# A change to a kernel

A Trainium2 kernel in raw Bass. Each change is traced through the code before it is run; then its result is given, and at the end why.

## The inputs

From the reference program:

~~~python
kernel_name = 'mk_adaln_ffn_d1_seqx_r8_1971d6'
~~~

The reference program's inputs, by name, type and shape:

~~~text
x: float32 [32, 128, 128]
fside_BxS_0: float32 [32, 128]
itok_BxSxS_0_4: int32 [32, 128, 128]
fside_BxSxS_0: float32 [32, 128, 128]
cond_2048: float32 [32, 256]
mask_BxS_ff1: float32 [32, 128]
mask_BxS_ff0: float32 [32, 128]
L0_cond_init_mem: float32 [1, 128]
L0_cond_w_qin: float32 [128, 128]
L0_cond_b_qin: float32 [128]
L0_cond_w_pl: float32 [128, 128]
L0_cond_b_pl: float32 [128]
L0_cond_w_pc: float32 [128, 128]
L0_cond_b_pc: float32 [128]
L0_cond_w_q: float32 [128, 384]
L0_cond_b_q: float32 [128]
L0_cond_w_k: float32 [128, 384]
L0_cond_b_k: float32 [128]
L0_cond_w_v: float32 [128, 384]
L0_cond_b_v: float32 [128]
L0_cond_w_pk: float32 [128, 128]
L0_cond_b_pk: float32 [128]
L0_cond_w_pv: float32 [128, 128]
L0_cond_b_pv: float32 [128]
L0_cond_w_mu: float32 [128, 256]
L0_cond_b_mu: float32 [128]
L0_cond_w_cb: float32 [128, 256]
L0_cond_b_cb: float32 [128]
L0_ffn_in_proj_w: float32 [384, 128]
L0_ffn_in_proj_b: float32 [384]
L0_ffn_out_proj_w: float32 [128, 128]
L0_ffn_out_proj_b: float32 [128]
L0_ffn_ln1_g: float32 [128]
L0_ffn_ln1_b: float32 [128]
L0_ffn_ln2_g: float32 [128]
L0_ffn_ln2_b: float32 [128]
L0_ffn_w_group: float32 [128, 4]
L0_ffn_b_group: float32 [4]
L0_ffn_w_expert: float32 [4, 128, 2]
L0_ffn_b_expert: float32 [4, 2]
L0_ffn_w1: float32 [8, 128, 256]
L0_ffn_b1: float32 [8, 256]
L0_ffn_w2: float32 [8, 256, 128]
L0_ffn_b2: float32 [8, 128]
~~~

## The kernel

This version passes the check below. Parts that the changes do not touch are left out, as marked.

~~~python
from contextlib import ExitStack
import numpy as np
import concourse.bass as bass
from concourse import mybir
F32 = mybir.dt.float32
BF16 = mybir.dt.bfloat16
I32 = mybir.dt.int32
ALU = mybir.AluOpType
ACT = mybir.ActivationFunctionType
AX_X = mybir.AxisListType.X
B, N, D = 32, 128, 128
TOK = B * N
GB = 4
G = B // GB
GT = GB * N
T_ITER = 4
TYPES = 4
ALPHA = 0.2
BIG = float(2.0 ** 53)
NPART = 3
QK = 2 * TYPES
GROUPS_E, EXPERTS, FF = 4, 8, 256
LOGITS = GROUPS_E + EXPERTS
WCOLS = {}
def _columns():
    at = 0
# ... lines 27 to 40 left out
HEADS = 16
HD = D // HEADS
VW = HD + 1
STRIP = 32
# ... lines 45 to 50 stand in the diff
SLOTS = TILES
COUNTED = 6
FIRST = -((EXPERTS * (N - 1) - COUNTED * GT) // N)
# ... lines 54 to 58 left out
EPS = 1e-5
# ... lines 60 to 67 stand in the diff
    return at
NC = _constants()
WORK = 17024
def shape_constants():
    c = np.zeros((128, NC), np.float32)
# ... lines 73 to 89 stand in the diff
    at["iota"][:] = np.arange(EXPERTS) - EXPERTS
    at["base"][:] = np.arange(EXPERTS) * REGION
    at["half"][:] = -0.5
    at["before"][:] = np.triu(np.ones((128, 128)), 1)
# ... lines 94 to 99 left out
def build(nc, x, xT, adj, mask, weights, rowvecs, consts, ids, w1, w2, b2, out):
    sorted_rows = nc.dram_tensor("sorted_rows", (DUMMY + N, ROW), F32, kind="Internal").ap()
    with ExitStack() as ctx:
        def sb(name, shape, dt=F32):
            return ctx.enter_context(nc.sbuf_tensor(name, shape, dt))
        def sem(name):
            return ctx.enter_context(nc.semaphore(name))
        x_t = sb("x_t", [128, TOK])
        ctx_t = sb("ctx_t", [128, TOK])
# ... lines 109 to 111 left out
        ident_h = sb("ident_h", [128, 128], BF16)
# ... lines 113 to 143 left out
        w_v = A(128, 2, GB, 2, D + QK)
        ck_w2 = A(128, T_ITER * B, TYPES)
        bk_w2 = A(128, T_ITER * B * TYPES)
# ... lines 147 to 149 left out
        w_x = A(128, B, D + TYPES + T_ITER * TYPES)
# ... lines 151 to 153 left out
        logit = A(128, GB, N)
        leaky = A(128, GB, N)
        expo = A(128, GB, N)
        prob = A(128, GB, N)
# ... lines 158 to 165 stand in the diff
        elu_e = sb("elu_e", [128, B])
        elu_s = sb("elu_s", [128, B])
        cmd = sb("cmd", [128, T_ITER, B])
        ck = sb("ck", [128, T_ITER * B])
        cv = sb("cv", [128, T_ITER, B])
        bq_w1 = sb("bq_w1", [128, TYPES])
        query_fold = sb("query_fold", [128, 3, TYPES])
# ... lines 173 to 180 stand in the diff
        inv = sb("inv", [128, GB])
        xc_s = Bf(128, 4, GT)
        v_a = Bf(128, 2, GB, VROW)
        nmp = Bf(128, 2, PER_R, N, dt=BF16)
# ... lines 185 to 239 left out
        turn = sb("turn", [128, EXPERTS])
# ... lines 241 to 270 left out
        def W(name, c=0, n=D):
            a = WCOLS[name][0] + c * D
            return w[:, a:a + n]
        def bias(name):
            a = WCOLS["bias"][0] + BIAS[name]
            return w[:, a:a + 1]
        def C(name):
            a, b = CCOLS[name]
            return cst[:, a:b]
# ... lines 280 to 282 left out
        def bank(name, shape, dt=F32):
            return ctx.enter_context(nc.psum_tensor(name, shape, dt))
# ... lines 285 to 296 stand in the diff
        ON = SC[:, 3, 0:N]
        Y0, Y1 = ST[:, 0, :], ST[:, 1, :]
        HB = ST[:, 2, 0:D + LOGITS]
        XT = [SC[:, 2, 0:D], SC[:, 1, 0:D]]
        HT = [ST[:, 0, 0:FF], SC[:, 0, 0:FF]]
        YB = [ST[:, 3, 0:D], SC[:, 3, 0:D]]
# ... lines 303 to 307 left out
        (z_chain, cmd_mm, cmd_ready, ck_mm, cv_mm, ck_ready,
         cv_ready, ckw2_ready, bkw2_ready, bqw1_ready, fold_mm, fold_ready, qfold_mm, kbias_mm,
         kbias_ready, qbias_mm, qbias_ready, consts_ready, wx_ready, wv_const) = (sem(n) for n in (
             "z_chain", "cmd_mm", "cmd_ready",
             "ck_mm", "cv_mm", "ck_ready", "cv_ready", "ckw2_ready", "bkw2_ready", "bqw1_ready", "fold_mm",
             "fold_ready", "qfold_mm", "kbias_mm", "kbias_ready", "qbias_mm", "qbias_ready",
             "consts_ready", "wx_ready", "wv_const"))
# ... lines 315 to 324 stand in the diff
        def S(name):
            if name not in sems:
                sems[name] = sem(name)
            return sems[name]
        STEPS = T_ITER * G
# ... lines 330 to 340 left out
        LAST = 6
# ... lines 342 to 351 stand in the diff
            eng.wait_ge(vx_mm, pair + 1)
            bs = slice(2 * pair, 2 * pair + 2)
            vb = V[:, 2 * (pair % 2):2 * (pair % 2) + 2, :]
            copy(vx[:, bs, :], vb[:, :, 0:D])
            copy(qkx[:, bs, :, 0:TYPES], vb[:, :, D:D + TYPES].unsqueeze(2).broadcast_to([128, 2, T_ITER, TYPES]))
            copy(qkx[:, bs, :, TYPES:QK], vb[:, :, D + TYPES:D + TYPES * (1 + T_ITER)]
                 .rearrange("p b (t i) -> p b t i", i=TYPES)).then_inc(read, 1)
        block = ctx.enter_context(nc.Block())
        @block.sync
        def _(sp):
# ... lines 362 to 365 left out
            sp.dma_start(x_t[:, :], xT).then_inc(in_x, 16)
# ... lines 367 to 413 left out
            for r in range(4):
# ... lines 415 to 420 stand in the diff
            pool.tensor_copy(w_x[:, :, D:D + TYPES],
                             query_fold[:, 0, :].unsqueeze(1).broadcast_to([128, B, TYPES])).then_inc(wx_ready, 1)
            for t in range(T_ITER):
# ... lines 424 to 429 left out
            def key_columns(t, g):
                pool.tensor_copy(w_v[:, g % 2, :, :, D + TYPES:D + QK],
                                 key_fold[:, 1:3, bass.ds(t, 1), g * GB:(g + 1) * GB, :]
                                 .rearrange("p c t b i -> p (t b) c i")).then_inc(wv_ready, 1)
# ... lines 434 to 436 left out
            for g in range(G):
                pool.wait_ge(vx_act, g + 1)
                pool.wait_ge(vx_dve, g + 1)
# ... lines 440 to 459 stand in the diff
            pool.memset(nmp[:, :, :, :], 0.0).then_inc(S("va_zero"), 1)
            pool.wait_ge(S("va_zero"), 1)
            for par in range(2):
                ones = v_a[:, par, :, 0:HEADS * VW].rearrange("p b (h c) -> p b h c", c=VW)[:, :, :, HD]
                pool.memset(ones, 1.0).then_inc(S("va_ones"), 1)
# ... lines 465 to 468 left out
                pool.tensor_tensor(rstd[:, :], ve[:, :], C("half"), ALU.pow).then_inc(S("rstd_ready"), 1)
            def rows_x1(p):
                pool.wait_ge(S("xn_ready"), p + 1)
                bc = lambda n: R(n).unsqueeze(1).broadcast_to([128, GB, D])
                row = rows[:, p % 2, :, :]
# ... lines 474 to 572 left out
        def _(pe):
            flat = "p a n -> p (a n)"
            pe.wait_ge(in_w, 16)
            pe.matmul(U[:, 0:B], W("qin"), w[:, WCOLS["fside"][0]:WCOLS["fside"][1]], start=True, stop=True)\
# ... lines 577 to 592 stand in the diff
                mm = pe.matmul(U[:, TYPES * c:TYPES * (c + 1)], W("wq", c),
                               w[:, WCOLS["w1t"][0]:WCOLS["w1t"][1]], start=True, stop=True)
            mm.then_inc(qfold_mm, 1)
# ... lines 596 to 604 stand in the diff
                if g >= 2:
                    pe.wait_ge(pl_done, g - 1)
                pe.matmul(TB[g % 2][:, :, :].rearrange(flat), W("pl"), x_t[:, g * GT:(g + 1) * GT],
                          start=True, stop=True).then_inc(pl_mm, 1)
            pe.wait_ge(wx_ready, 1 + T_ITER)
            pe.wait_ge(wv_const, 4)
            for b in range(B):
                if b % 2 == 0 and b >= GB:
                    pe.wait_ge(vx_act if b % GB == 0 else vx_dve, b // GB)
                mm = pe.matmul(V[:, b % GB, 0:D + TYPES * (1 + T_ITER)], x_t[:, b * N:(b + 1) * N], w_x[:, b, :],
# ... lines 615 to 737 stand in the diff
                    .then_inc(S("cond_mm"), 1)
            def query(g, out):
                pe.wait_ge(S("cond_ready"), g + 1)
                pe.matmul(out, W("wi", 0), xc_s[:, g % 4, :], start=True, stop=True).then_inc(S("query_mm"), 1)
            def key(g, out):
                pe.wait_ge(S("cond_ready"), g + 1)
                pe.matmul(out, W("wi", 1), xc_s[:, g % 4, :], start=True, stop=True).then_inc(S("key_mm"), 1)
            def value(g, out):
                for b in range(GB):
                    mm = pe.matmul(out[:, b * N:(b + 1) * N], xc_s[:, g % 4, b * N:(b + 1) * N], W("wi", 2),
                                   start=True, stop=True)
                mm.then_inc(S("value_mm"), 1)
            def scores(v):
                g, b = divmod(v, GB)
                if b == 0:
# ... lines 753 to 760 stand in the diff
                                   k_m[at, g % 2, :, b * N:(b + 1) * N], start=True, stop=True)
                    if r % 2:
                        mm.then_inc(S("s_mm"), 1)
            def turned_scores(v):
# ... lines 765 to 773 left out
                for r in range(ROWS_R):
                    at = slice(STRIP * r, STRIP * (r + 1))
                    mm = pe.matmul(ST[:, r, :], ones_h[at, :], rhs_m[at, v % 2, :], start=False, stop=True)
                    if r % 2:
                        mm.then_inc(S("st_mm"), 1)
            def turn_tops(v):
                pe.wait_ge(S("parts_chain"), 4 * (v + 1))
                for i in range(PER_R):
                    mm = pe.transpose(MT[:, i * N:(i + 1) * N], nmp[:, v % 2, i, :], ident_h[:, :])
# ... lines 783 to 942 left out
            for k in range(SLOTS + LAST - 1):
# ... lines 944 to 961 left out
                if 0 <= t < SLOTS:
# ... lines 963 to 971 left out
                    for f in range(2):
                        mm = pe.matmul(HT[t % 2][:, f * N:(f + 1) * N], w1_r[:, t % 4, f * 128:(f + 1) * 128],
                                       xt_s[:, t % 2, :], start=True, stop=True)
                    mm.then_inc(S("ht_mm"), 1)
                if k < SLOTS:
# ... lines 977 to 984 left out
# ... lines 985 to 991 stand in the diff
# ... lines 992 to 996 left out
            dve.tensor_scalar(q_base[:, :], elu_s[:, :], -1.0, None, ALU.add).then_inc(z_chain, 1)
# ... lines 998 to 1005 left out
            dve.tensor_copy(ident_h[:, :], C("ident")).then_inc(consts_ready, 1)
# ... lines 1007 to 1020 left out
            for i in range(TYPES):
                dve.tensor_scalar(penalty[:, :, i, :], adjs, float(i + 1), -BIG, ALU.not_equal, ALU.mult)\
                    .then_inc(pen_done, 1)
# ... lines 1024 to 1032 stand in the diff
            for pair in range(1, B // 2, 2):
                vx_out(dve.tensor_copy, dve, vx_dve, pair)
            def pl_times_pc(s, g):
                dve.wait_ge(pc_done, s + 1)
                dve.scalar_tensor_tensor(plpc[:, g % 2, :], PC[:, :], bias("pc"), pl_t[:, g * GT:(g + 1) * GT],
                                         ALU.add, ALU.mult).then_inc(plpc_done, 1)
# ... lines 1039 to 1050 left out
            def score_columns(s, t, g):
                dve.wait_ge(v_done, s + 1)
                dve.tensor_tensor(qk[:, :, :], V[:, :, D:D + QK],
# ... lines 1054 to 1146 stand in the diff
                dst = v_a[:, g % 2, :, 0:HEADS * VW].rearrange("p b (h c) -> p b h c", c=VW)
                for b in range(GB):
                    op = dve.tensor_tensor(dst[:, b, :, 0:HD],
                                           src[:, b * N:(b + 1) * N].rearrange("p (h c) -> p h c", c=HD),
                                           R("iv").rearrange("p (h c) -> p h c", c=HD), ALU.add)
                op.then_inc(S("value_ready"), 1)
# ... lines 1153 to 1199 left out
                dve.scalar_tensor_tensor(C("gdir"), Y1[:, 0:LOGITS], -1.0 / D, gsum[:, 0, :], ALU.mult, ALU.add)\
# ... lines 1201 to 1204 left out
                dve.tensor_scalar(gsum[:, 0, :], C("gdir"), bias("bo"), None, ALU.mult).then_inc(S("gate_consts"), 1)
# ... lines 1206 to 1234 left out
            def route(p, links):
                bc = lambda ap, n: ap.unsqueeze(2).broadcast_to([128, GB, n])
                per_batch = lambda ap, n: ap.unsqueeze(1).broadcast_to([128, GB, n])
                for n in links:
# ... lines 1239 to 1248 left out
                        op = dve.scalar_tensor_tensor(pick[:, :, :], dg[:, :, :], 0.0, per_batch(C("pref"), 4),
                                                      ALU.is_equal, ALU.mult)
# ... lines 1251 to 1268 left out
                        op = dve.tensor_tensor(oh_h[:, :, :], per_batch(C("iota"), EXPERTS), bc(ev[:, :], EXPERTS),
                                               ALU.is_equal)
# ... lines 1271 to 1290 left out
                    elif n == 21:
                        op = dve.tensor_reduce(slot[:, :], rk2[:, :, :], AX_X, ALU.add)
                    else:
                        op = dve.tensor_copy(slot_i[:, p % 2, :], slot[:, :])
# ... lines 1295 to 1301 stand in the diff
            dve.memset(cs_h[:, :], 0.0).then_inc(S("cs_zero"), 1)
# ... lines 1303 to 1345 left out
                then(dve.tensor_tensor(pad_at[:, :], cnt[:, :], C("base"), ALU.add))
# ... lines 1347 to 1457 left out
        def _(act):
            act.wait_ge(z_chain, 3)
            act.activation(elu_e[:, :], elu_n[:, :], ACT.Exp).then_inc(z_chain, 1)
# ... lines 1461 to 1473 stand in the diff
                    .then_inc(fold_ready if c < 2 else msg_evac, 1)
            act.wait_ge(qfold_mm, 1)
            act.activation(query_fold[:, :, :].rearrange("p c i -> p (c i)"), U[:, 0:3 * TYPES], ACT.Copy)\
                .then_inc(S("u_out"), 1)
            for g in range(G):
                act.wait_ge(pl_mm, g + 1)
                act.activation(pl_t[:, g * GT:(g + 1) * GT], TB[g % 2][:, :, :].rearrange("p a n -> p (a n)"),
                               ACT.Identity, bias=bias("pl")).then_inc(pl_done, 1)
            for pair in range(0, B // 2, 2):
                vx_out(act.copy, act, vx_act, pair)
            def probabilities_out(s):
                act.wait_ge(pt_done, s + 1)
                act.activation(prob_t[:, :, :], PT[:, :, :], ACT.Copy).then_inc(pt_evac, 1)
            def message_out(s, t, g):
                act.wait_ge(msg_done, s + 1)
                for b in range(GB):
                    scale = cv[:, bass.ds(t, 1), g * GB + b:g * GB + b + 1].rearrange("p t b -> p (t b)")
                    op = act.activation(msg_s[:, b * N:(b + 1) * N], M[:, b, :], ACT.Copy, scale=scale)
                op.then_inc(msg_evac, 1)
# ... lines 1493 to 1503 stand in the diff
                    act.wait_ge(pt_done, s)
# ... lines 1505 to 1518 stand in the diff
                    act.activation(ctx_t[:, g * GT:(g + 1) * GT], U[:, :], ACT.Identity, bias=bias("mu"))\
                        .then_inc(S("u_out"), 1)
                else:
                    act.wait_ge(ctx_done, G + s)
# ... lines 1523 to 1550 stand in the diff
            def query_out(g, src):
                act.wait_ge(S("query_mm"), g + 1)
                act.activation(q_s[:, g % 2, :], src, ACT.Identity, scale=float(HD) ** -0.5, bias=iq_s[:, :])\
                    .then_inc(S("query_ready"), 1)
            def key_out(g, src):
                act.wait_ge(S("key_mm"), g + 1)
                act.activation(k_s[:, g % 2, :], src, ACT.Identity, bias=bias("ik")).then_inc(S("key_ready"), 1)
            def mask_queries(g):
                act.wait_ge(S("query_ready"), g + 1)
# ... lines 1560 to 1691 left out
    qt, bqt, wes = a["fside_BxSxS_0"], a["mask_BxS_ff0"], a["cond_2048"]
# ... lines 1693 to 1724 left out
~~~

## The check

Each version is built for the chip and then run in the instruction-level simulator with its race detector on. The run must end, and the outputs must be finite and agree with the reference within bounds. A version can fail by a data race, a semaphore race, a deadlock, NaN or inf, wrong values, a read of memory that it has not written, or a refusal by the build. The simulator fills memory that was never written with NaN and refuses most reads of bytes that still belong to an earlier tile.

## Change 1, to the kernel above

~~~diff
--- before.py
+++ after.py
@@ -45,6 +45,7 @@
 ROWS_R = D // STRIP
 PER_R = HEADS // ROWS_R
 VROW = 192
+VPITCH = 176
 REGION = TOK + N
 ROW = 260
 TILES = TOK // N + EXPERTS - 1
@@ -60,8 +61,7 @@
 CCOLS = {}
 def _constants():
     at = 0
-    for name, n in (("ident", 128), ("gdir", LOGITS), ("ones", 128), ("kmask", 4), ("qind", 4), ("isq", 4), ("isk", 4),
-                    ("hmask", PER_R), ("pref", 4), ("iota", 8), ("base", 8), ("half", 4), ("before", 128),
+    for name, n in (("ident", 128), ("gdir", LOGITS), ("ones", 128), ("hmask", PER_R), ("pref", 4), ("iota", 8), ("base", 8), ("half", 4), ("before", 128),
                     ("start", 32), ("upto", 64), ("tile", 40), ("less", NPART - 1)):
         CCOLS[name] = (at, at + n)
         at += n
@@ -73,17 +73,6 @@
     at = {n: c[:, a:b] for n, (a, b) in CCOLS.items()}
     at["ident"][:] = np.eye(128)
     at["ones"][:] = 1.0
-    for row in range(128):
-        b, r = divmod(row, 32)
-        part, j = divmod(r, QK)
-        if part >= NPART:
-            continue
-        if j < TYPES:
-            at["qind"][row, j] = 1.0
-            at["isq"][row, b] = 1.0
-        else:
-            at["kmask"][row, j - TYPES] = 1.0
-            at["isk"][row, b] = 1.0
     for p in range(128):
         at["hmask"][p, p // HD % PER_R] = 1.0
     at["pref"][:] = np.arange(GROUPS_E, 0, -1)
@@ -158,8 +147,8 @@
         prob_t = A(128, GB, N)
         msg_s = A(128, GT)
         ctx_raw = A(128, GT)
-        t_rhs = sb("t_rhs", [128, TYPES, N], BF16)
-        t_lhs = sb("t_lhs", [128, GB, N], BF16)
+        spread = sb("spread", [128, 1 + TYPES, GB, STRIP], BF16)
+        turned = sb("turned", [128, 1 + TYPES, N], BF16)
         q_base = sb("q_base", [128, B])
         elu_z = sb("elu_z", [128, B])
         elu_n = sb("elu_n", [128, B])
@@ -173,8 +162,7 @@
         qbias = sb("qbias", [128, TYPES])
         qk = sb("qk", [128, GB, QK])
         res1 = sb("res1", [128, GB, QK])
-        parts = sb("parts", [128, GB, 32], BF16)
-        sel_s = sb("sel_s", [128, N], BF16)
+        parts = sb("parts", [128, GB, NPART, QK], BF16)
         neg_top = sb("neg_top", [128, GB])
         shift = sb("shift", [128, GB])
         total = sb("total", [128, GB])
@@ -285,12 +273,14 @@
         SC = bank("SC", [128, ROWS_R, GT])
         ST = bank("ST", [128, ROWS_R, GT])
         four = lambda ap: ap.rearrange("p (a n) -> p a n", a=4)
-        T0, T1 = four(SC[:, 0, :]), four(SC[:, 1, :])
-        V = SC[:, 2:4, :].rearrange("p r (a c) -> p (r a) c", c=256)
-        PC, PT, M, U = ST[:, 0, :], four(ST[:, 1, :]), four(ST[:, 2, :]), ST[:, 3, :]
-        TB = [T0, T1]
-        SEL = PT[:, 0, 0:N // 2].bitcast(BF16)
-        X0, X1 = SC[:, 2, :], SC[:, 3, :]
+        TB = [four(SC[:, b, :]) for b in range(GB)]
+        wide_v = ST[:, 0:2, :].rearrange("p r c -> p (r c)")
+        V = wide_v[:, 0:GB * VPITCH].rearrange("p (a c) -> p a c", c=VPITCH)
+        SEL = wide_v[:, GB * VPITCH:2 * GT].bitcast(BF16)
+        PT = M = four(ST[:, 2, :])
+        PC = U = ST[:, 3, :]
+        M0, PT0, PC0 = four(SC[:, 2, :]), four(SC[:, 3, :]), ST[:, 2, :]
+        X0, X1 = ST[:, 0, :], ST[:, 1, :]
         OT = SC[:, 0, :]
         OQ = SC[:, 1, :]
         MT = SC[:, 2, 0:GT // 2].bitcast(BF16)
@@ -315,10 +305,10 @@
         pl_mm, pl_done, vx_mm, vx_act, vx_dve, pen_done = (sem(n) for n in (
             "pl_mm", "pl_done", "vx_mm", "vx_act", "vx_dve", "pen_done"))
         (pc_done, plpc_done, wv_ready, v_done, qk_done, hi_done, res1_done, mid_done, parts_done,
-         v_evac, sel_done, sel_copied, ops_done, t_done, red_done, top_done, shift_done, leaky_done, exp_done,
+         v_evac, sel_done, sel_copied, placed, t_done, red_done, top_done, shift_done, leaky_done, exp_done,
          inv_done, prob_done, pt_done, pt_evac, msg_done, msg_evac, mu_done, ctx_done) = (sem(n) for n in (
              "pc_done", "plpc_done", "wv_ready", "v_done", "qk_done", "hi_done", "res1_done", "mid_done",
-             "parts_done", "v_evac", "sel_done", "sel_copied", "ops_done", "t_done", "red_done",
+             "parts_done", "v_evac", "sel_done", "sel_copied", "placed", "t_done", "red_done",
              "top_done", "shift_done", "leaky_done", "exp_done", "inv_done", "prob_done", "pt_done",
              "pt_evac", "msg_done", "msg_evac", "mu_done", "ctx_done"))
         sems = {}
@@ -342,10 +332,11 @@
         def rounds(eng, step):
             with eng.Fori(0, T_ITER - 1) as t:
                 for g in range(G):
-                    step(t, g, True, True)
+                    step(t, g)
             for g in range(G):
-                s = (T_ITER - 1) * G + g
-                step(T_ITER - 1, g, s + 1 < STEPS, s + 2 < STEPS)
+                step(T_ITER - 1, g)
+        def ahead(t, g, k):
+            return not isinstance(t, int) or t * G + g + k < STEPS
         def after(t, g, k):
             return t + (g + k) // G, (g + k) % G
         def vx_out(copy, eng, read, pair):
@@ -415,6 +406,12 @@
                 sp.wait_ge(S(f"sent{r}"), 16 * len(range(r, SLOTS, 4)))
         @block.gpsimd
         def _(pool):
+            pool.memset(spread[:, :, :, :], 0.0).then_inc(S("spread_ready"), 1)
+            pool.wait_ge(S("spread_ready"), 1)
+            rows_of = lambda ap: ap[:, :, :, 0:NPART * QK].rearrange("p k b (n j) -> p k b n j", j=QK)
+            pool.memset(rows_of(spread)[:, 0, :, :, TYPES], 1.0).then_inc(S("spread_ready"), 1)
+            for i in range(TYPES):
+                pool.memset(rows_of(spread)[:, 1 + i, :, :, i], 1.0).then_inc(S("spread_ready"), 1)
             pool.wait_ge(S("u_out"), 1)
             pool.wait_ge(fold_ready, 2)
             pool.wait_ge(msg_evac, 1)
@@ -440,20 +437,32 @@
                 bs = slice(g * GB, (g + 1) * GB)
                 pool.tensor_tensor(vx[:, bs, :], vx[:, bs, :], R("bv").unsqueeze(1).broadcast_to([128, GB, D]), ALU.add)\
                     .then_inc(S("vx_ready"), 1)
-            pool.wait_ge(v_done, 1)
-            key_columns(0, 2)
+            def place(s):
+                if not (isinstance(s, int) and s == 0):
+                    pool.wait_ge(sel_done, s)
+                pool.wait_ge(parts_done, s + 1)
+                pool.wait_ge(S("spread_ready"), 2 + TYPES)
+                pool.tensor_copy(rows_of(spread)[:, 0, :, :, 0:TYPES], parts[:, :, :, 0:TYPES]).then_inc(placed, 1)
+                pool.tensor_copy(rows_of(spread)[:, 1:1 + TYPES, :, :, TYPES],
+                                 parts[:, :, :, TYPES:QK].rearrange("p b n i -> p i b n")).then_inc(placed, 1)
+            place(0)
+            for k in range(2, 5):
+                pool.wait_ge(v_done, k - 1)
+                key_columns(0, k)
+                place(k - 1)
             def masked_context(s, t, g):
                 pool.wait_ge(S("u_out"), s + 2)
                 cols = slice(g * GT, (g + 1) * GT)
                 pool.tensor_tensor(ctx_t[:, cols], ctx_raw[:, :], mask_b[:, cols], ALU.mult).then_inc(ctx_done, 1)
-            def step(t, g, front, ahead):
+            def step(t, g):
                 s = t * G + g
-                last_round = isinstance(t, int) and t == T_ITER - 1
-                if not (last_round and s + 3 >= STEPS):
-                    pool.wait_ge(v_done, s + 2)
-                    key_columns(*after(t, g, 3))
-                if not last_round:
+                if ahead(t, g, 5):
+                    pool.wait_ge(v_done, s + 4)
+                    key_columns(*after(t, g, 5))
+                if not isinstance(t, int):
                     masked_context(s, t, g)
+                if ahead(t, g, 4):
+                    place(s + 4)
             rounds(pool, step)
             pool.wait_ge(ctx_done, STEPS)
             pool.memset(v_a[:, :, :, :], 0.0).then_inc(S("va_zero"), 1)
@@ -577,16 +586,16 @@
                 .then_inc(z_chain, 1)
             pe.wait_ge(z_chain, 6)
             for t in range(T_ITER):
-                mm = pe.matmul(M[:, t, 0:B], W("qt", t), q_base[:, :], start=True, stop=True)
+                mm = pe.matmul(M0[:, t, 0:B], W("qt", t), q_base[:, :], start=True, stop=True)
             mm.then_inc(cmd_mm, 1)
             pe.wait_ge(cmd_ready, T_ITER)
             cmds = cmd[:, :, :].rearrange("p t b -> p (t b)")
-            pe.matmul(PT[:, 0, :], W("pk"), cmds, start=True, stop=True).then_inc(ck_mm, 1)
+            pe.matmul(PT0[:, 0, :], W("pk"), cmds, start=True, stop=True).then_inc(ck_mm, 1)
             pe.matmul(U[:, 0:N], W("pv"), cmds, start=True, stop=True).then_inc(cv_mm, 1)
             pe.wait_ge(in_w2, 16)
             pe.wait_ge(ckw2_ready, 1)
             folds = ck_w2[:, :, :].rearrange("p a i -> p (a i)")
-            for c, bk in enumerate((T0, T1, M)):
+            for c, bk in enumerate((TB[0], TB[1], M0)):
                 pe.matmul(bk[:, :, :].rearrange(flat), W("wk", c), folds, start=True, stop=True).then_inc(fold_mm, 1)
             pe.wait_ge(cv_ready, 1)
             for c in range(3):
@@ -596,9 +605,9 @@
             pe.wait_ge(in_c, 16)
             pe.wait_ge(ck_ready, 1)
             pe.wait_ge(bkw2_ready, 1)
-            pe.matmul(PT[:, :, :].rearrange(flat), C("ones"), bk_w2[:, :], start=True, stop=True).then_inc(kbias_mm, 1)
+            pe.matmul(PT0[:, :, :].rearrange(flat), C("ones"), bk_w2[:, :], start=True, stop=True).then_inc(kbias_mm, 1)
             pe.wait_ge(bqw1_ready, 1)
-            pe.matmul(PC[:, 0:TYPES], C("ones"), bq_w1[:, :], start=True, stop=True).then_inc(qbias_mm, 1)
+            pe.matmul(PC0[:, 0:TYPES], C("ones"), bq_w1[:, :], start=True, stop=True).then_inc(qbias_mm, 1)
             pe.wait_ge(in_x, 16)
             pe.wait_ge(fold_ready, 2)
             for g in range(G):
@@ -615,123 +624,130 @@
                                start=True, stop=True)
                 if b % 2:
                     mm.then_inc(vx_mm, 1)
-            def pc(s, g):
+            def pc(s, g, evac):
                 pe.wait_ge(ctx_done, s + 1)
-                pe.wait_ge(plpc_done, s)
+                if not (isinstance(s, int) and s == 0):
+                    pe.wait_ge(plpc_done, s)
+                pe.wait_ge(S("u_out"), evac)
                 pe.matmul(PC[:, :], W("pc"), ctx_t[:, g * GT:(g + 1) * GT], start=True, stop=True).then_inc(pc_done, 1)
-            def v_context(s, g, b):
+            def v_product(s, g):
                 pe.wait_ge(wv_ready, s + 1)
-                pe.wait_ge(qk_done, s)
-                pe.wait_ge(v_evac, s)
-                pe.matmul(V[:, b, 0:D + QK], ctx_t[:, g * GT + b * N:g * GT + (b + 1) * N],
-                          w_v[:, g % 2, b, 0, :], start=b % 2 == 0, stop=False)
-            def v_product(s, g):
+                if not (isinstance(s, int) and s == 0):
+                    pe.wait_ge(qk_done, s)
+                    pe.wait_ge(v_evac, s)
+                for b in range(GB):
+                    pe.matmul(V[:, b, 0:D + QK], ctx_t[:, g * GT + b * N:g * GT + (b + 1) * N],
+                              w_v[:, g % 2, b, 0, :], start=b in (0, 3), stop=False)
                 pe.wait_ge(plpc_done, s + 1)
                 for b in range(GB):
                     mm = pe.matmul(V[:, b, 0:D + QK], plpc[:, g % 2, b * N:(b + 1) * N],
-                                   w_v[:, g % 2, b, 1, :], start=False, stop=b % 2 == 1)
+                                   w_v[:, g % 2, b, 1, :], start=False, stop=b in (2, 3))
                 mm.then_inc(v_done, 1)
-            def sel(s):
-                pe.wait_ge(parts_done, s + 1)
-                if not (isinstance(s, int) and s < 2):
-                    pe.wait_ge(pt_evac, s - 1)
-                pe.transpose(SEL, parts[:, :, :].rearrange("p b r -> p (b r)"), ident_h[:, :]).then_inc(sel_done, 1)
-            def penalties(s, g, bs):
-                for b in bs:
-                    pe.wait_ge(red_done, s * GB + max(b - 1, 0))
-                    pe.matmul(TB[b % 2][:, :, :].rearrange(flat), ident_h[:, :],
+            def turn_parts(s):
+                pe.wait_ge(placed, 2 * s + 2)
+                if not (isinstance(s, int) and s == 0):
+                    pe.wait_ge(sel_copied, s)
+                for k in range(1 + TYPES):
+                    mm = pe.transpose(SEL[:, k * N:(k + 1) * N], spread[:, k, :, :].rearrange("p b r -> p (b r)"),
+                                      ident_h[:, :])
+                mm.then_inc(sel_done, 1)
+            def penalties(s, g):
+                if not (isinstance(s, int) and s == 0):
+                    pe.wait_ge(red_done, s)
+                for b in range(GB):
+                    pe.matmul(TB[b].rearrange(flat), ident_h[:, :],
                               penalty[:, g * GB + b, :, :].rearrange("p i m -> p (i m)"), start=True, stop=False)
-            def score_products(s, bs):
-                for b in bs:
-                    pe.matmul(TB[b % 2][:, :, :].rearrange(flat), t_lhs[:, b, :],
-                              t_rhs[:, :, :].rearrange("p i m -> p (i m)"), start=False, stop=True).then_inc(t_done, 1)
-            def first_scores(s, g):
-                pe.wait_ge(ops_done, s + 1)
-                score_products(s, (0, 1))
-            def last_scores(s, g):
-                pe.wait_ge(S("lhs_done"), s + 1)
-                for b in (2, 3):
-                    penalties(s, g, (b,))
-                    score_products(s, (b,))
+            def score_products(s):
+                pe.wait_ge(sel_copied, s + 1)
+                for b in range(GB):
+                    at = slice(STRIP * b, STRIP * (b + 1))
+                    mm = pe.matmul(TB[b].rearrange(flat), turned[at, 0, :],
+                                   turned[at, 1:1 + TYPES, :].rearrange("p i m -> p (i m)"), start=False, stop=True)
+                mm.then_inc(t_done, 1)
             def turn(s):
                 pe.wait_ge(prob_done, s + 1)
-                pe.wait_ge(sel_copied, STEPS if isinstance(s, int) and s + 1 == STEPS else s + 2)
+                pe.wait_ge(msg_evac, s + 1)
                 for b in range(GB):
                     mm = pe.transpose(PT[:, b, :], prob[:, b, :], C("ident"))
                 mm.then_inc(pt_done, 1)
             def message(s, g):
                 pe.wait_ge(pt_evac, s + 1)
                 pe.wait_ge(v_evac, s + 1)
-                pe.wait_ge(msg_evac, s + 1)
                 for b in range(GB):
                     mm = pe.matmul(M[:, b, :], v_s[:, g % 4, b, :], prob_t[:, b, :], start=True, stop=True)
                 mm.then_inc(msg_done, 1)
             def update_context(s, g):
                 pe.wait_ge(S("u_out"), s + 1)
+                pe.wait_ge(plpc_done, s + 5 if not isinstance(s, int) else min(s + 5, STEPS))
                 pe.matmul(U[:, :], W("mu", 0), ctx_t[:, g * GT:(g + 1) * GT], start=True, stop=False)
             def update_message(s, g):
                 pe.wait_ge(msg_evac, s + 2)
                 pe.matmul(U[:, :], W("mu", 1), msg_s[:, :], start=False, stop=True).then_inc(mu_done, 1)
             pe.wait_ge(qbias_ready, 1)
             pe.wait_ge(kbias_ready, 1)
-            pc(0, 0)
+            pc(0, 0, 1)
             pe.wait_ge(S("wv_query"), 2)
             pe.wait_ge(vx_act, B // GB)
             pe.wait_ge(vx_dve, B // GB)
-            for b in range(GB):
-                v_context(0, 0, b)
             v_product(0, 0)
-            pc(1, 1)
-            pe.wait_ge(consts_ready, 2)
-            sel(0)
-            for b in range(GB):
-                v_context(1, 1, b)
+            pc(1, 1, 1)
             v_product(1, 1)
+            pe.wait_ge(consts_ready, 1)
+            turn_parts(0)
+            pc(2, 2, 1)
             pe.wait_ge(pl_done, G)
             pe.wait_ge(pen_done, TYPES)
-            penalties(0, 0, (0, 1))
-            first_scores(0, 0)
-            last_scores(0, 0)
-            pe.wait_ge(sel_copied, 1)
-            sel(1)
-            penalties(1, 1, (0, 1))
-            pc(2, 2)
-            def step(t, g, front, ahead):
-                s, n, m = t * G + g, (g + 1) % G, (g + 2) % G
+            pe.wait_ge(msg_evac, 1)
+            penalties(0, 0)
+            score_products(0)
+            v_product(2, 2)
+            turn_parts(1)
+            pc(3, 3, 1)
+            penalties(1, 1)
+            score_products(1)
+            v_product(3, 3)
+            turn_parts(2)
+            pc(4, 4, 1)
+            turn(0)
+            message(0, 0)
+            penalties(2, 2)
+            turn_parts(3)
+            def step(t, g):
+                s = t * G + g
                 last_round = isinstance(t, int)
-                if front:
-                    first_scores(s + 1, n)
-                turn(s)
-                if front:
-                    last_scores(s + 1, n)
-                if last_round and g == G - 2:
-                    query(0, PC)
+                if ahead(t, g, 2):
+                    score_products(s + 2)
+                update_context(s, g)
+                update_message(s, g)
+                if ahead(t, g, 1):
+                    turn(s + 1)
+                if ahead(t, g, 4):
+                    v_product(s + 4, (g + 4) % G)
+                if ahead(t, g, 5):
+                    pc(s + 5, (g + 5) % G, s + 2)
+                if last_round and g == G - 4:
                     pe.wait_ge(v_evac, STEPS)
                     pe.wait_ge(qk_done, STEPS)
+                    pe.wait_ge(S("u_out"), STEPS - G + 2)
+                    cond(0, X0)
+                if last_round and g == G - 3:
+                    pe.wait_ge(sel_copied, STEPS)
+                    query(0, X1)
                     key(0, X0)
-                    value(0, X1)
+                if last_round and g == G - 2:
+                    pe.wait_ge(S("key_ready"), 1)
+                    value(0, X0)
+                    pe.wait_ge(S("query_ready"), 1)
+                    pe.wait_ge(S("u_out"), STEPS - G + 3)
+                    cond(1, X1)
                 if last_round and g == G - 1:
                     scores(0)
-                if ahead:
-                    for b in range(GB):
-                        v_context(s + 2, m, b)
-                    v_product(s + 2, m)
-                message(s, g)
-                if not (last_round and s + 3 >= STEPS):
-                    pc(s + 3, (g + 3) % G)
-                if ahead:
-                    sel(s + 2)
-                if ahead:
-                    penalties(s + 2, m, (0, 1))
-                update_context(s, g)
-                if last_round and g == G - 3:
-                    pe.wait_ge(plpc_done, STEPS)
-                    pe.wait_ge(S("u_out"), STEPS - G + 2)
-                    cond(0, PC)
-                if last_round and g == G - 1:
-                    pe.wait_ge(S("u_out"), STEPS - G + 3)
-                    cond(1, PC)
-                update_message(s, g)
+                if ahead(t, g, 1):
+                    message(s + 1, (g + 1) % G)
+                if ahead(t, g, 3):
+                    penalties(s + 3, (g + 3) % G)
+                if ahead(t, g, 4):
+                    turn_parts(s + 4)
             def cond(g, out):
                 pe.matmul(out, W("cb", 0), x_t[:, g * GT:(g + 1) * GT], start=True, stop=False)
                 pe.matmul(out, W("cb", 1), ctx_t[:, g * GT:(g + 1) * GT], start=False, stop=True)\
@@ -753,8 +769,7 @@
                     pe.wait_ge(S("query_ready"), g + 1)
                     pe.wait_ge(S("km_ready"), PER_R * (g + 1))
                 if v == 0:
-                    pe.wait_ge(red_done, STEPS * GB)
-                    pe.wait_ge(S("value_ready"), 1)
+                    pe.wait_ge(red_done, STEPS)
                 for r in range(ROWS_R):
                     at = slice(STRIP * r, STRIP * (r + 1))
                     mm = pe.matmul(SC[:, r, :], q_s[at, g % 2, b * N:(b + 1) * N],
@@ -985,7 +1000,6 @@
                     pe.transpose(XT[k % 2], tile_s[:, k % RING, 0:D], C("ident")).then_inc(S("xt_mm"), 1)
         @block.vector
         def _(dve):
-            dve.memset(parts[:, :, :], 0.0).then_inc(consts_ready, 1)
             dve.wait_ge(in_w, 16)
             dve.wait_ge(z_chain, 1)
             dve.tensor_scalar(elu_z[:, :], U[:, 0:B], bias("qin"), None, ALU.add).then_inc(z_chain, 1)
@@ -1024,9 +1038,9 @@
                 if i == 1:
                     dve.wait_ge(kbias_mm, 1)
                     dve.tensor_copy(kbias[:, :, :, :].rearrange("p t b i -> p (t b i)"),
-                                    PT[:, :, :].rearrange("p a n -> p (a n)")).then_inc(kbias_ready, 1)
+                                    PT0[:, :, :].rearrange("p a n -> p (a n)")).then_inc(kbias_ready, 1)
                     dve.wait_ge(qbias_mm, 1)
-                    dve.tensor_copy(qbias[:, :], PC[:, 0:TYPES]).then_inc(qbias_ready, 1)
+                    dve.tensor_copy(qbias[:, :], PC0[:, 0:TYPES]).then_inc(qbias_ready, 1)
             dve.wait_ge(in_mask, 16)
             dve.wait_ge(pen_done, TYPES)
             dve.tensor_scalar(ctx_t[:, :], mask_b[:, :], bias("init"), None, ALU.mult).then_inc(ctx_done, G)
@@ -1054,93 +1068,67 @@
                                   qkx[:, g * GB:(g + 1) * GB, bass.ds(t, 1), :].rearrange("p b t j -> p (b t) j"),
                                   ALU.add).then_inc(qk_done, 1)
                 dve.wait_ge(qk_done, s + 1)
-                dve.tensor_copy(parts[:, :, 0:QK], qk[:, :, :]).then_inc(hi_done, 1)
+                if not (isinstance(s, int) and s == 0):
+                    dve.wait_ge(placed, 2 * s)
+                dve.tensor_copy(parts[:, :, 0, :], qk[:, :, :]).then_inc(hi_done, 1)
             def score_parts(s):
                 dve.wait_ge(hi_done, s + 1)
-                dve.tensor_tensor(res1[:, :, :], qk[:, :, :], parts[:, :, 0:QK], ALU.subtract).then_inc(res1_done, 1)
+                dve.tensor_tensor(res1[:, :, :], qk[:, :, :], parts[:, :, 0, :], ALU.subtract).then_inc(res1_done, 1)
                 dve.wait_ge(res1_done, s + 1)
-                dve.tensor_copy(parts[:, :, QK:2 * QK], res1[:, :, :]).then_inc(mid_done, 1)
+                dve.tensor_copy(parts[:, :, 1, :], res1[:, :, :]).then_inc(mid_done, 1)
                 dve.wait_ge(mid_done, s + 1)
-                dve.tensor_tensor(parts[:, :, 2 * QK:3 * QK], res1[:, :, :], parts[:, :, QK:2 * QK], ALU.subtract)\
+                dve.tensor_tensor(parts[:, :, 2, :], res1[:, :, :], parts[:, :, 1, :], ALU.subtract)\
                     .then_inc(parts_done, 1)
             def v_out(s, g):
                 dve.tensor_tensor(v_s[:, g % 4, :, :], V[:, :, 0:D], vx[:, g * GB:(g + 1) * GB, :], ALU.add)\
                     .then_inc(v_evac, 1)
-            def score_rows(s):
-                dve.wait_ge(sel_done, s + 1)
-                if not (isinstance(s, int) and s == 0):
-                    dve.wait_ge(S("lhs_done"), s)
-                dve.tensor_copy(sel_s[:, :], SEL).then_inc(sel_copied, 1)
-            def score_operands(s):
-                dve.wait_ge(sel_copied, s + 1)
-                if not (isinstance(s, int) and s == 0):
-                    dve.wait_ge(t_done, s * GB)
-                for i in range(TYPES):
-                    dve.tensor_scalar(t_rhs[:, i, :], sel_s[:, :], C("kmask")[:, i:i + 1], C("qind")[:, i:i + 1],
-                                      ALU.mult, ALU.add)
-                for b in range(GB // 2):
-                    op = dve.tensor_scalar(t_lhs[:, b, :], sel_s[:, :], C("isq")[:, b:b + 1], C("isk")[:, b:b + 1],
-                                           ALU.mult, ALU.add)
-                op.then_inc(ops_done, 1)
-            def leaky_out(s, h):
-                bs = slice(2 * h, 2 * h + 2)
-                dve.wait_ge(red_done, s * GB + 2 * h + 2)
-                dve.scalar_tensor_tensor(leaky[:, bs, :], logit[:, bs, :], ALPHA, logit[:, bs, :], ALU.mult, ALU.max)\
+            def scores_out(s):
+                dve.wait_ge(t_done, s + 1)
+                dve.tensor_reduce(logit[:, :, :], SC[:, :, :].rearrange("p b (i m) -> p b m i", i=TYPES), AX_X, ALU.max)\
+                    .then_inc(red_done, 1)
+                dve.wait_ge(red_done, s + 1)
+                dve.tensor_reduce(neg_top[:, :], logit[:, :, :], AX_X, ALU.max, negate=True).then_inc(top_done, 1)
+                dve.scalar_tensor_tensor(leaky[:, :, :], logit[:, :, :], ALPHA, logit[:, :, :], ALU.mult, ALU.max)\
                     .then_inc(leaky_done, 1)
-            def scores_max(s, h):
-                for b in (2 * h, 2 * h + 1):
-                    dve.wait_ge(t_done, s * GB + b + 1)
-                    dve.tensor_reduce(logit[:, b, :], TB[b % 2][:, :, :].rearrange("p i m -> p m i"), AX_X, ALU.max)\
-                        .then_inc(red_done, 1)
-            def top(s, h):
-                bs = slice(2 * h, 2 * h + 2)
-                dve.wait_ge(red_done, s * GB + 2 * h + 2)
-                dve.tensor_reduce(neg_top[:, bs], logit[:, bs, :], AX_X, ALU.max, negate=True).then_inc(top_done, 1)
-            def top_out(s, h):
-                bs = slice(2 * h, 2 * h + 2)
-                dve.wait_ge(top_done, 2 * s + h + 1)
-                dve.scalar_tensor_tensor(shift[:, bs], neg_top[:, bs], ALPHA, neg_top[:, bs], ALU.mult, ALU.min)\
+                dve.wait_ge(top_done, s + 1)
+                dve.scalar_tensor_tensor(shift[:, :], neg_top[:, :], ALPHA, neg_top[:, :], ALU.mult, ALU.min)\
                     .then_inc(shift_done, 1)
-            def scores_out(s):
-                for h in range(2):
-                    scores_max(s, h)
-                    top(s, h)
-                    leaky_out(s, h)
-                    top_out(s, h)
             def inverse(s):
-                dve.wait_ge(exp_done, (s + 1) * GB)
+                dve.wait_ge(exp_done, s + 1)
                 dve.reciprocal(inv[:, :], total[:, :]).then_inc(inv_done, 1)
-            score_columns(0, 0, 0)
-            score_parts(0)
+            def columns(s, t, g):
+                score_columns(s, t, g)
+                score_parts(s)
+            columns(0, 0, 0)
             dve.wait_ge(S("vx_ready"), G)
             v_out(0, 0)
             pl_times_pc(1, 1)
-            score_rows(0)
-            score_operands(0)
-            score_columns(1, 0, 1)
-            score_parts(1)
+            columns(1, 0, 1)
+            v_out(1, 1)
+            pl_times_pc(2, 2)
             scores_out(0)
-            v_out(1, 1)
+            columns(2, 0, 2)
+            v_out(2, 2)
+            pl_times_pc(3, 3)
             inverse(0)
-            score_rows(1)
-            score_operands(1)
-            pl_times_pc(2, 2)
-            def step(t, g, front, ahead):
+            scores_out(1)
+            columns(3, 0, 3)
+            v_out(3, 3)
+            pl_times_pc(4, 4)
+            inverse(1)
+            def step(t, g):
                 s = t * G + g
-                tn, n = after(t, g, 2)
-                if front:
-                    scores_out(s + 1)
-                if ahead:
-                    score_columns(s + 2, tn, n)
-                    score_parts(s + 2)
-                    v_out(s + 2, n)
-                    score_rows(s + 2)
-                if front:
-                    inverse(s + 1)
-                if ahead:
-                    score_operands(s + 2)
-                if not (isinstance(t, int) and s + 3 >= STEPS):
-                    pl_times_pc(s + 3, (g + 3) % G)
+                tn, n = after(t, g, 4)
+                if ahead(t, g, 2):
+                    scores_out(s + 2)
+                if ahead(t, g, 4):
+                    columns(s + 4, tn, n)
+                if ahead(t, g, 5):
+                    pl_times_pc(s + 5, (g + 5) % G)
+                if ahead(t, g, 2):
+                    inverse(s + 2)
+                if ahead(t, g, 4):
+                    v_out(s + 4, n)
             def value_out(g, src):
                 dve.wait_ge(S("value_mm"), g + 1)
                 dve.wait_ge(S("va_ones"), 2)
@@ -1295,7 +1283,7 @@
                     op.then_inc(S("route_chain"), 1)
             rounds(dve, step)
             dve.wait_ge(in_bv, 16)
-            value_out(0, X1)
+            value_out(0, X0)
             dve.tensor_copy(before_h[:, :], C("before")).then_inc(S("halves_ready"), 1)
             dve.tensor_copy(ones_h[:, :], C("ones")).then_inc(S("halves_ready"), 1)
             dve.memset(cs[:, :], 0.0).then_inc(S("cs_zero"), 1)
@@ -1461,13 +1449,13 @@
             act.wait_ge(in_w, 16)
             act.wait_ge(cmd_mm, 1)
             for t in range(T_ITER):
-                act.activation(cmd[:, t, :], M[:, t, 0:B], ACT.Identity, bias=bias(f"qt{t}")).then_inc(cmd_ready, 1)
+                act.activation(cmd[:, t, :], M0[:, t, 0:B], ACT.Identity, bias=bias(f"qt{t}")).then_inc(cmd_ready, 1)
             act.wait_ge(ck_mm, 1)
-            act.activation(ck[:, :], PT[:, 0, :], ACT.Identity, bias=bias("pk")).then_inc(ck_ready, 1)
+            act.activation(ck[:, :], PT0[:, 0, :], ACT.Identity, bias=bias("pk")).then_inc(ck_ready, 1)
             act.wait_ge(cv_mm, 1)
             act.activation(cv[:, :, :].rearrange("p t b -> p (t b)"), U[:, 0:N], ACT.Identity, bias=bias("pv"))\
                 .then_inc(cv_ready, 1)
-            for c, bk in enumerate((T0, T1, M)):
+            for c, bk in enumerate((TB[0], TB[1], M0)):
                 act.wait_ge(fold_mm, c + 1)
                 act.activation(key_fold[:, c, :, :, :].rearrange("p t b i -> p (t b i)"),
                                bk[:, :, :].rearrange("p a n -> p (a n)"), ACT.Copy)\
@@ -1493,11 +1481,12 @@
             def exps(s):
                 if not (isinstance(s, int) and s == 0):
                     act.wait_ge(prob_done, s)
+                act.wait_ge(shift_done, s + 1)
+                act.wait_ge(leaky_done, s + 1)
                 for b in range(GB):
-                    act.wait_ge(shift_done, 2 * s + b // 2 + 1)
-                    act.wait_ge(leaky_done, 2 * s + b // 2 + 1)
-                    act.activation(expo[:, b, :], leaky[:, b, :], ACT.Exp, bias=shift[:, b:b + 1],
-                                   accum_out=total[:, b:b + 1]).then_inc(exp_done, 1)
+                    op = act.activation(expo[:, b, :], leaky[:, b, :], ACT.Exp, bias=shift[:, b:b + 1],
+                                        accum_out=total[:, b:b + 1])
+                op.then_inc(exp_done, 1)
             def probabilities(s):
                 act.wait_ge(inv_done, s + 1)
                 if not (isinstance(s, int) and s == 0):
@@ -1505,14 +1494,11 @@
                 for b in range(GB):
                     op = act.activation(prob[:, b, :], expo[:, b, :], ACT.Copy, scale=inv[:, b:b + 1])
                 op.then_inc(prob_done, 1)
-            def left_operands(s):
-                act.wait_ge(sel_copied, s + 1)
+            def parts_turned(s):
+                act.wait_ge(sel_done, s + 1)
                 if not (isinstance(s, int) and s == 0):
-                    act.wait_ge(t_done, s * GB)
-                for b in range(GB // 2, GB):
-                    op = act.activation(t_lhs[:, b, :], sel_s[:, :], ACT.Identity, scale=C("isq")[:, b:b + 1],
-                                        bias=C("isk")[:, b:b + 1])
-                op.then_inc(S("lhs_done"), 1)
+                    act.wait_ge(t_done, s)
+                act.activation(turned[:, :, :].rearrange("p k m -> p (k m)"), SEL, ACT.Copy).then_inc(sel_copied, 1)
             def context(s, t, g):
                 if isinstance(t, int) and t == T_ITER - 1:
                     act.wait_ge(mu_done, s + 1)
@@ -1523,28 +1509,33 @@
                     act.wait_ge(mu_done, s + 1)
                     act.activation(ctx_raw[:, :], U[:, :], ACT.Identity, bias=bias("mu")).then_inc(S("u_out"), 1)
             act.wait_ge(cv_ready, 1)
-            left_operands(0)
+            parts_turned(0)
+            parts_turned(1)
             exps(0)
-            left_operands(1)
             probabilities(0)
-            def step(t, g, front, ahead):
+            parts_turned(2)
+            probabilities_out(0)
+            exps(1)
+            probabilities(1)
+            def step(t, g):
                 s = t * G + g
-                probabilities_out(s)
-                if front:
-                    exps(s + 1)
+                last_round = isinstance(t, int)
                 message_out(s, t, g)
-                if front:
-                    probabilities(s + 1)
-                if ahead:
-                    left_operands(s + 2)
-                if isinstance(t, int) and g == G - 3:
-                    cond_out(0, PC)
-                if isinstance(t, int) and g == G - 2:
+                if ahead(t, g, 3):
+                    parts_turned(s + 3)
+                context(s, t, g)
+                if ahead(t, g, 1):
+                    probabilities_out(s + 1)
+                if ahead(t, g, 2):
+                    exps(s + 2)
+                    probabilities(s + 2)
+                if last_round and g == G - 4:
+                    cond_out(0, X0)
+                if last_round and g == G - 3:
+                    query_out(0, X1)
                     key_out(0, X0)
-                    query_out(0, PC)
-                if isinstance(t, int) and g == G - 1:
-                    cond_out(1, PC)
-                context(s, t, g)
+                if last_round and g == G - 2:
+                    cond_out(1, X1)
             def cond_out(g, src):
                 act.wait_ge(S("cond_mm"), g + 1)
                 act.activation(xc_s[:, g % 4, :], src, ACT.Identity, bias=bias("cb")).then_inc(S("cond_ready"), 1)
~~~

### Trace

1. The diff, hunk by hunk.
- `VPITCH = 176`; four constants (16 columns) leave `CCOLS`, with their fill loop.
- `t_rhs`, `t_lhs`, `sel_s` go; `spread` and `turned` arrive; `parts` becomes [128, 4, 3, 8].
- PSUM: `TB` is the four SC banks; `V` and `SEL` pack into ST0 and ST1; `PT = M` is ST2; `PC = U` is ST3; `M0`, `PT0`, `PC0` serve setup; `X0`, `X1` are ST0, ST1.
- `ops_done` becomes `placed`; `rounds` and `ahead` are reshaped.
- Pool: spread fill, `place`, deeper `key_columns`.
- PE: setup bank names, `turn_parts`, four-bank scores, a pipeline four to five steps deep, moved tail products.
- DVE: whole-step score reductions, new order. ACT: `parts_turned`, new order, moved tail evacuations.

2. Constants and space. Removed: 1024 + 1024 + 256 (`sel_s`) + 64 (constants) + 256 (old `parts`) = 2624 bytes per partition. Added: 1280 + 1280 + 192 = 2752. Growth is 128 bytes; the total cannot be formed from the printed lines.

3. PSUM columns. `V[:, b]` starts at 0, 176, 352, 528. The widest write is 148, so b=2 ends at 500, inside ST0, and b=3 runs 528 to 676 in ST1. `SEL` is 704 to 1024: 320 fp32 words, 640 bf16 = 5 × 128, in ST1. No matmul crosses a bank.
Accumulation: `start=b in (0, 3)` opens ST0 once and ST1 once; b=1 and b=2 find their bits clear. A bf16 transpose clears its bank's bits (the Trainium skill, PSUM page), so a `SEL` transpose inside an open V group would do harm. `v_product` issues both passes together, with no transpose between. The arithmetic closes.

4. Spread contents. Strip b has rows 8n+j. Plane 0 holds q parts at j=0..3 and 1.0 at j=4; plane 1+i holds 1.0 at j=i and the key part of type i at j=4. The product is q_i + k_i summed over three parts. Rows 24 to 31 stay zero from the first memset. `spread_ready` reaches 1 + 1 + 4 = 6 = `2 + TYPES`. `ident_h` is now the only printed `consts_ready` increment, and PE waits for 1. Each row strip writes its own SC bank, which the row-tile rule requires. Values close.

5. Rings. `w_v` has two slots: `key_columns` for s+5 waits `v_done` s+4, so product s+3 is finished. `v_s` has four: `v_out(s+4)` follows `v_done` s+5, and PE issued `message(s)` earlier. `plpc` for s+5 follows product s+4. `turned` waits `t_done`; `spread` waits `sel_done`; `parts` waits `placed`. `prob_t` is overwritten only after ACT waited `msg_done` in `message_out`. These close.

6. Deadlock? Prologue: place(0) → turn_parts(0) → parts_turned(0) → score_products(0) → scores_out(0) → exps(0) → inverse(0). PE then issues v_product(2), turn_parts(1), pc(3), v_product(3), turn_parts(2), pc(4), turn(0), each fed by the DVE order printed. A middle step, s=10: score_products(12) needs `sel_copied` 13, from ACT step 9; update_context needs `plpc_done` 15, from DVE step 9; turn(11) needs `prob_done` 12, from ACT step 9; v_product(14) needs `v_evac` 14, from DVE step 9; pc(15) needs `u_out` 12, from context(10), whose `mu_done` 11 is earlier in the same PE step. Last: s=27 runs v_product(31), s=28 penalties(31), s=29 score_products(31), s=30 turn(31). `ctx_done` ends at 8 + 24 = 32. No cycle appears.

7. Shared banks in the vx loop. Formerly V had pitch 256, so pair 0 lay in one bank and pair 1 in another. Now b=0, 1 and 2 all lie in ST0. PE increments `vx_mm` after b=1. ACT then runs `copy(vx[:, bs, :], vb[:, :, 0:D])`, reading V[0:2] in ST0. PE's wait stands under `b % 2 == 0 and b >= GB`, so b=2 has no wait and writes V[2], columns 352 to 500 of ST0. What orders that write with ACT's read? Nothing printed: the wait for `vx_act` comes first at b=4.
The bytes differ, 0 to 351 against 352 to 500. The PSUM page states, however, that a TensorE write and a ScalarE read of one bank and quadrant collide even at disjoint columns, so ordering must be by bank × quadrant. All 128 partitions are used here, so the quadrants coincide. This is a bank conflict.

8. The same loop at b=4. PE waits `vx_act` 1 and writes V[0] in ST0. DVE may still be reading pair 1, whose V[2] is also in ST0; `vx_dve` is waited for only at b=6. ACT's read of pair 2 may also meet DVE's read of pair 1 in ST0, and the page counts read against read as a collision. The old pair-by-bank waits no longer match the packing.

9. V against SEL in ST1. PE issues v_product(1), then turn_parts(0). DVE's `columns(1)` starts on `v_done` 2 and reads V[3] in ST1. turn_parts(0) waits only `placed` 2, which follows `parts_done` 1, so its transposes write `SEL` in ST1 unordered with that read. ACT's parts_turned(0) reads `SEL` while DVE may be in `v_out(1)`, also ST1. The pattern recurs: parts_turned(s+3) can overlap v_product(s+4), since the latter waits only for DVE's V reads.

10. Reused banks ST2 and ST3. `turn` waits `msg_evac` s+1, `message` waits `pt_evac`, `pc` waits `u_out`, `update_context` waits `plpc_done`. Setup use of SC2 closes with `msg_evac` 1, of SC3 with `kbias_ready`, of ST2 with `qbias_ready`. These are ordered for the whole bank.

11. Tail. cond(0, X0) waits `v_evac` 32 and `qk_done` 32; query(0, X1) waits `sel_copied` 32; value waits `key_ready`; cond(1) waits `query_ready`. `scores(0)` drops `value_ready` since value has left SC3. Whether the first attention write into ST0 waits for `value_out(0)` stands in lines left out.

12. Weighing. Arithmetic, rings and progress close on the printed lines. The earliest fault is step 7, present from the first vx pair: PE writes ST0 for b=2 with no order against ACT reading ST0. Steps 8 and 9 are further unordered bank pairs. The remaining doubt is whether the detector compares PSUM by bank or only by bytes, because every such pair touches disjoint bytes. The forecast is a race reported as a bank conflict.

Verdict before the run: it fails with a data race (chance of passing: 35 in 100).

### Result

The version failed with a data race.

~~~text
PsumBankConflict: PSUM bank conflict (core 0): Activation READ(ST) and the earlier PE WRITE(ST) both use PSUM bank 4, partitions 0-31, and nothing orders them: the earlier instruction is PE instruction #26 and engine Activation is only synchronized with PE instructions through #25.
Prior Instruction I-1950 :  PE Matmult out=[dt.float32@ST_set+352:[[2048, 128], [1, 148]]] in=[dt.float32@room_w_set+10664:[[17024, 128], [1, 148]], dt.float32@x_t_set+256:[[4096, 128], [1, 128]]] start_tensor_calc=True stop_tensor_calc=True tile_size=(128, 128) tile_position=(0, 0) 
Current Instruction I-8790 : ACT TensorCopy wait:S[vx_mm]>=1 out=[dt.float32@room_v_set+4096:[[8192, 128], [1, 256]]] in=[dt.float32@ST_set:[[2048, 128], [176, 2], [1, 128]]] 
~~~

## Trying a fix

Step 7 found it: PE instruction #26 is the b=2 matmul at `ST` column 352, and ACT's TensorCopy with `vx_mm>=1` reads pair 0 there, both in bank 4. Pairs need separate banks, hence a 256-column view. Steps 8 and 9 name the same slip; `SEL` needs waits.

~~~diff
--- before.py
+++ after.py
@@ -278,4 +278,5 @@
         V = wide_v[:, 0:GB * VPITCH].rearrange("p (a c) -> p a c", c=VPITCH)
         SEL = wide_v[:, GB * VPITCH:2 * GT].bitcast(BF16)
+        V_PAIRS = wide_v.rearrange("p (a c) -> p a c", c=2 * N)
         PT = M = four(ST[:, 2, :])
         PC = U = ST[:, 3, :]
@@ -343,5 +344,5 @@
             eng.wait_ge(vx_mm, pair + 1)
             bs = slice(2 * pair, 2 * pair + 2)
-            vb = V[:, 2 * (pair % 2):2 * (pair % 2) + 2, :]
+            vb = V_PAIRS[:, 2 * (pair % 2):2 * (pair % 2) + 2, :]
             copy(vx[:, bs, :], vb[:, :, 0:D])
             copy(qkx[:, bs, :, 0:TYPES], vb[:, :, D:D + TYPES].unsqueeze(2).broadcast_to([128, 2, T_ITER, TYPES]))
@@ -621,5 +622,5 @@
                 if b % 2 == 0 and b >= GB:
                     pe.wait_ge(vx_act if b % GB == 0 else vx_dve, b // GB)
-                mm = pe.matmul(V[:, b % GB, 0:D + TYPES * (1 + T_ITER)], x_t[:, b * N:(b + 1) * N], w_x[:, b, :],
+                mm = pe.matmul(V_PAIRS[:, b % GB, 0:D + TYPES * (1 + T_ITER)], x_t[:, b * N:(b + 1) * N], w_x[:, b, :],
                                start=True, stop=True)
                 if b % 2:
@@ -646,4 +647,5 @@
             def turn_parts(s):
                 pe.wait_ge(placed, 2 * s + 2)
+                pe.wait_ge(v_evac, s + 2 if isinstance(s, int) and s < 3 else s + 1)
                 if not (isinstance(s, int) and s == 0):
                     pe.wait_ge(sel_copied, s)
@@ -723,4 +725,5 @@
                     turn(s + 1)
                 if ahead(t, g, 4):
+                    pe.wait_ge(sel_copied, s + 4)
                     v_product(s + 4, (g + 4) % G)
                 if ahead(t, g, 5):
~~~

`V_PAIRS` puts alternate pairs in ST0 and ST1, matching the old `vx_act` and `vx_dve` waits. The `v_evac` wait orders all V reads before `SEL` is written; `sel_copied` orders ACT's read before the next V write, and earlier products already follow it through `score_products`. The counts 2, 3, 4, 4 and then s+5 show no cycle. Space is unchanged. The main risk is a hidden conflict in the tail's left-out lines. Chance of passing: 73 in 100.

The patched version passed the check.

The run confirms that the three mends together pass the check; the patched version was not run on a chip. It cures the fault: `V_PAIRS` separates the pairs, and the two waits order V against `SEL` in ST1. The packing at `VPITCH` stays for the main steps. What it gives up is overlap: `turn_parts` now waits for `v_out`, up to one step ahead in the prologue, and the loop's `v_product` waits for ACT's read of `SEL`. No run tested a hunk alone.

## Why change 1 failed

The deciding rule is from the Trainium skill's PSUM page, and the message agrees with it: order accesses of two engines by bank and quadrant, not by bytes. A chip would be harmed if the two overlap in time: that page measures a collision error and wrong read data even at disjoint columns.

The same copy and guard were safe before the change, because pitch 256 put neighbouring pairs in different banks, and the waits on `vx_act` and `vx_dve` guard the reuse of each bank.

The trace in hindsight. The forecast before the first run was right, and step 7 decided it.

One statement in step 9 is false: it says `v_product` "waits only for DVE's V reads". It also waits for `wv_ready` and `plpc_done`. What is missing is a wait on `sel_copied`, so the overlap it describes stands (not run).

The result settles step 12's doubt: for two engines in PSUM, the check compares by bank and quadrant, not only by bytes. The faults of steps 8 and 9 were not reached in the failing run. The patched version has neither: `V_PAIRS` separates the pairs, and `v_evac` before `turn_parts` and `sel_copied` before the loop's `v_product` separate V from `SEL`. Step 11 left one order to omitted lines.

To carry over. When a change repacks PSUM tiles at a smaller pitch, list which tiles now share a bank, and recheck every wait that relied on the old one-pair-per-bank layout, even where the bytes stay disjoint.
